# A change to a kernel

A Trainium2 kernel in raw Bass. Each change is traced through the code before it is run; then its result is given, and at the end why.

## The inputs

From the reference program:

~~~python
kernel_name = 'mk_perceiver_d1_seqx_r4_dd0b7d'
~~~

The reference program's inputs, by name, type and shape:

~~~text
x: float32 [16, 64, 256]
ctx_1024: float32 [16, 1601, 256]
L0_xattn_Wq: float32 [256, 512]
L0_xattn_Wk: float32 [256, 512]
L0_xattn_Wv: float32 [256, 512]
L0_xattn_Wo: float32 [512, 256]
L0_xattn_bo: float32 [256]
L0_attn_Wq: float32 [256, 256]
L0_attn_bq: float32 [256]
L0_attn_Wk: float32 [256, 256]
L0_attn_bk: float32 [256]
L0_attn_Wv: float32 [256, 256]
L0_attn_bv: float32 [256]
L0_attn_Wo: float32 [256, 256]
L0_attn_bo: float32 [256]
L0_ffn_w_gate: float32 [1024, 256]
L0_ffn_w_up: float32 [1024, 256]
L0_ffn_w_down: float32 [256, 1024]
~~~

## The kernel

This version passes the check below. Parts that the changes do not touch are left out, as marked.

~~~python
from contextlib import ExitStack
import concourse.bass as bass
from concourse import mybir
F32 = mybir.dt.float32
F32R = mybir.dt.float32r
BF16 = mybir.dt.bfloat16
ACT = mybir.ActivationFunctionType
ALU = mybir.AluOpType
AX = mybir.AxisListType
P = 128
BANK = 512
ROUND = 1.5 * 2.0 ** 23
MASKED = -1e30
def perceiver_layer(nc, a, out):
    NB, S, D = a["x"].shape
    M = a["ctx_nat"].shape[1]
    HID = a["xWq"].shape[1]
    DH = 64
    NH = HID // DH
    SCALE = DH ** -0.5
    KD = D // P
    NJ = NH // 2
    NQ = NH * S
    NT = -(-M // P)
# ... lines 25 to 29 left out
    ROWS = NB * S
# ... lines 31 to 33 left out
    AH, AD = 16, D // 16
    HO = P // AD
    F = a["w_gate"].shape[1]
    FT = F // P
# ... lines 38 to 41 left out
    with ExitStack() as ctx:
# ... lines 43 to 46 left out
        halves = [ctx.enter_context(nc.psum_tensor(name, [P, 4, BANK], F32)) for name in ("low", "high")]
# ... lines 48 to 77 left out
        rinv = sb("rinv", [P, NJ, 2, S])
# ... lines 79 to 87 left out
        xnT, wq = (prob1[:, at:at + KD * n].rearrange("p (k r) -> p k r", k=KD)
                   for at, n in ((RT * D, ROWS), (RT * D + KD * ROWS, HID)))
# ... lines 90 to 95 left out
        causal2 = sb("causal2", [P, 2, S])
        causal = sb("causal", [P, S], BF16)
# ... lines 98 to 113 left out
        def in_prob(half, at, n):
            return (prob0, prob1)[half][:, at:at + 2 * n].rearrange("p (t d) -> p t d", t=2)
        x_a, xn_a = in_prob(1, 0, D), in_prob(1, 2 * D, D)
        at = 4 * D
        q_sb = in_prob(1, at, KD * P).rearrange("p t (o r) -> p t o r", o=KD)
        at += 2 * KD * P
        k2 = in_prob(1, at, 4 * P).rearrange("p t (o b j k) -> p t o b j k", o=KD, b=2, j=2)
        at += 8 * P
        pT = in_prob(1, at, AH * S).rearrange("p t (g r) -> p t g r", g=FT)
        at += 2 * AH * S
        soft = in_prob(1, at, AH * S)
        assert at + 2 * AH * S <= NT * NQ
# ... lines 126 to 129 left out
        cn_hi_f = cn_hi[:, :, :].rearrange("p t d -> p (t d)")
        cn_lo_f = cn_lo[:, :, :].rearrange("p t d -> p (t d)")
        def pair_parts(at, n, w):
            return tuple(f[:, at:at + n * w].rearrange("p (k r) -> p k r", k=n) for f in (cn_hi_f, cn_lo_f))
        h_in = pair_parts(0, NJ, PW)
        xT = pair_parts(NJ * PW, KD, PW)
        oT = pair_parts((NJ + KD) * PW, KD, PW)
        raw_n_f = raw_n[:, :, :, :].rearrange("p a t d -> p (a t d)")
        VC = 2 * AD + 2
        VW = 4 * FT * VC
        v_blk = raw_n_f[:, 0:VW].rearrange("p (t b g c) -> p t b g c", t=2, b=2, g=FT)
        o_sb = raw_n_f[:, VW:VW + 2 * D].rearrange("p (t d) -> p t d", t=2)
        at = VW + 2 * D
        bo2_bc = raw_n_f[:, at:at + D]
        hqT = raw_t[:, :, :, :].rearrange("p a k n -> p a (k n)").bitcast(BF16)[:, :, 0:F]
        a_ps, f_ps = ps[0:4], ps[4:8]
        a_all, f_all = halves
        nmax_a = sb("nmax_a", [P, 2, AH])
        rinv_a = sb("rinv_a", [P, 2, AH])
        stats_p = sb("stats_p", [P, 2, 2, 6])
        mv_p = sb("mv_p", [P, 2, 2, 2])
        var_p = sb("var_p", [P, 2, 2])
        rstd_p = sb("rstd_p", [P, 2, 2])
        spare = sb("spare", [P, 4])
        (amax, aclip, ainv, ascale, a2, c_h, hmax, hraw, habs, hinv, hscale, out_k) = (
            sb(name, [P, 2]) for name in ("amax", "aclip", "ainv", "ascale", "a2", "c_h", "hmax", "hraw", "habs", "hinv",
                                          "hscale", "out_k"))
        wkT = prob0[:, 8 * NQ:8 * NQ + NJ * D].rearrange("p (k n) -> p k n", k=NJ)
        wv = prob0[:, 10 * NQ:10 * NQ + KD * HID].rearrange("p (k n) -> p k n", k=KD)
        ld_x = [sem(f"ld_x{h}") for h in range(2)]
        ld_wq = sem("ld_wq")
        ld_wk = sem("ld_wk")
        ld_w = sem("ld_w")
        ld_t = [sem(f"ld_t{i}") for i in range(2)]
        ld_n = [sem(f"ld_n{i}") for i in range(2)]
        stored = sem("stored")
        ident_ok = sem("ident_ok")
        pads_ok = sem("pads_ok")
        ln_v = sem("ln_v")
        ln_p = sem("ln_p")
        xn_ok = sem("xn_ok")
        xt_ok = sem("xt_ok")
        xt_out = sem("xt_out")
        q_ok = sem("q_ok")
        q_out = sem("q_out")
        qs_hi_ok = sem("qs_hi_ok")
        qs_ok = sem("qs_ok")
        qp_ok = sem("qp_ok")
        qp_hi_ok = sem("qp_hi_ok")
        qp_lo_ok = sem("qp_lo_ok")
        t_hi_ok = sem("t_hi_ok")
        t_lo_ok = sem("t_lo_ok")
        n_hi_ok = sem("n_hi_ok")
        n_lo_ok = sem("n_lo_ok")
        score_ok = sem("score_ok")
        raw_ok = sem("raw_ok")
        bank_free = sem("bank_free")
        top_turned = sem("top_turned")
        row_top_ok = sem("row_top_ok")
        max_ok = sem("max_ok")
        shift_ok = sem("shift_ok")
        exp_ok = sem("exp_ok")
        pt_hi_ok = sem("pt_hi_ok")
        pt_lo_ok = sem("pt_lo_ok")
        pv_ok = sem("pv_ok")
        added = sem("added")
        sum_hi_ok = sem("sum_hi_ok")
        sum_lo_ok = sem("sum_lo_ok")
        sums_ok = sem("sums_ok")
        rinv_ok = sem("rinv_ok")
        acc_hi_ok = sem("acc_hi_ok")
        acc_lo_ok = sem("acc_lo_ok")
        w_hi_ok = sem("w_hi_ok")
        w_lo_ok = sem("w_lo_ok")
        ot_ok = sem("ot_ok")
        heads_ok = sem("heads_ok")
        T = {name: sem("t_" + name) for name in (
            "heads_hi", "heads_lo", "y1", "x1", "stats1", "mv1", "var1", "rstd1", "xn1", "xt", "xt_hi", "xt_lo",
            "k_ps", "q_ps", "v_ps", "k2", "q_sb", "v_sb", "score", "smax", "shifted", "exp",
            "turned", "turned_out", "pv", "rinv", "o", "ot", "ot_hi", "ot_lo", "y2", "bias",
            "x2", "kept", "stats2", "mv2", "var2", "rstd2", "xn2", "amax", "aclip", "ainv", "ascale",
            "xround", "xqt", "xqt_out", "gate", "up", "relu", "relu2", "hid", "hmax", "a2", "c", "hraw", "habs",
            "hinv", "hscale", "out_k", "hround", "ht", "ht_out", "y3", "x3")}
        ld_sq = [sem(f"ld_sq{n}") for n in range(3)]
        ld_f = [sem(f"ld_f{n}") for n in range(3)]
        ld_b = sem("ld_b")
        ld_bo2 = sem("ld_bo2")
        biasq_ok = sem("biasq_ok")
        own2_ok = sem("own2_ok")
        biask_ok = sem("biask_ok")
        sq_hi_ok = sem("sq_hi_ok")
        sq_lo_ok = sem("sq_lo_ok")
        zero_v = sem("zero_v")
        masks_ok = sem("masks_ok")
        sides_ok = sem("sides_ok")
        causal_ok = sem("causal_ok")
        wabs_ok = sem("wabs_ok")
        wsum_ok = sem("wsum_ok")
        wtotal_ok = sem("wtotal_ok")
        wmean_ok = sem("wmean_ok")
        wscale_ok = sem("wscale_ok")
        wclip_ok = sem("wclip_ok")
        wround_ok = sem("wround_ok")
        wq8_ok = sem("wq8_ok")
        hidk_ok = sem("hidk_ok")
        bo_ok = sem("bo_ok")
        def is_last(p):
            return isinstance(p, int) and p == RT // 2 - 1
        PAIRS = NB // 2
        def q_bank(h, j):
            return acc_ps[j] if h == 1 else acc_ps[2 + j % 2]
        def starts(b):
            return isinstance(b, int) and b == 0
        def more_than_one(b):
            return not (isinstance(b, int) and b < 2)
        NF = 2 * KD
        NA = NT - 1
        LEAD = 4
        EVEN = [[("score", 1, t + LEAD, t)] for t in range(9)] + [[("fold", k, h, 9 + 2 * k + h) for h in range(2)]
                                                                   for k in range(KD)] + [
            [("score", 2, 0, 13)], [("score", 2, 1, 14)]]
        ODD = [[("score", 1, 2, 15)], [("score", 1, 3, 16)], [("score", 1, 4, 17)],
               [("score", 1, 5, 18), ("score", 1, 6, 19)], [("score", 1, 7, 20)], [("score", 1, 8, 21)],
               [("score", 1, 9, 22), ("score", 1, 10, 23)], [("score", 1, 11, 24)], [("score", 1, 12, 25)]] + [
            [("score", 2, u, 26 + u)] for u in range(LEAD)]
        USES = 30
        BEFORE = NT + LEAD
        def used(pair, i):
            return pair * USES + (BEFORE + i)
        def bank(i):
            return score_ps[(BEFORE + i) % 2]
        def pieces(par, t, more, last):
            out = []
            for kind, x, y, i in (EVEN, ODD)[par][t]:
                if kind == "fold" and more or kind == "score" and (more or par == 0 and x == 1 and last):
                    out.append((kind, x, y, i))
            return out
        y_first = [ps[0], None, ps[1], None]
        x_first = ps[1]
        last_pair = [b[:, :].rearrange("p (j b r) -> p j b r", j=2, b=2) for b in (acc_ps[1], acc_ps[3])]
        loop_pair = [b[:, :].rearrange("p (j b r) -> p j b r", j=2, b=2) for b in (acc_ps[3], acc_ps[2])]
        block = ctx.enter_context(nc.Block())
        def cols(t):
            return P if t < NT - 1 else LAST
        def home(par, t):
            i = NT * par + t
            return i % 3 if i < 2 * NT - 8 else (i - (2 * NT - 8)) % 4
        @block.sync
        def _(sp):
            def load_t(b, c):
                lo, hi = CH[c]
                sp.dma_start(raw_t[:, c % 2, :, 0:hi - lo],
                             a["ctx_t"][b, :, lo:hi].rearrange("(k p) m -> p k m", p=P)).then_inc(ld_t[c % 2], 16)
            def load_n(b, g):
                lo, hi = GR[g]
                if hi < NT:
                    sp.dma_start(raw_n[:, g % 2, :, :],
# ... lines 287 to 375 left out
        def _(pool):
# ... lines 377 to 392 left out
            def split_p(b, par, t):
                n, at = cols(t), home(par, t)
                pool.wait_ge(pt_hi_ok, b * NT + (t + 1))
                pool.tensor_tensor(pt_lo[0:n, at, :], prob[0:n, par, t, :], pt_hi[0:n, at, :].bitcast(F32),
# ... lines 397 to 405 left out
            def place_q(pair):
                pool.wait_ge(qs_hi_ok, pair + 1)
                pool.tensor_tensor(qs_lo, heads[:, :, bass.ds(pair * 2 * S, 2 * S)], qs_hi.bitcast(F32), ALU.subtract
# ... lines 409 to 428 left out
            for h in range(2):
                here = slice(h * RT // 2, (h + 1) * RT // 2)
# ... lines 431 to 440 left out
            pool.affine_select(out=causal2[:, :, :], in_=causal2[:, :, :], compare_op=ALU.is_ge, fill=MASKED,
                               base=0, pattern=[[-S, 2], [-1, S]], channel_multiplier=1).then_inc(masks_ok, 1)
            pool.affine_select(out=own[:, :], in_=own[:, :], compare_op=ALU.is_ge, fill=0.0,
                               base=0, pattern=[[-AD, HO]], channel_multiplier=1).then_inc(masks_ok, 1)
            pool.wait_ge(masks_ok, 5)
            pool.affine_select(out=own[:, :], in_=own[:, :], compare_op=ALU.is_ge, fill=0.0,
                               base=AD - 1, pattern=[[AD, HO]], channel_multiplier=-1).then_inc(masks_ok, 1)
            pool.wait_ge(xn_ok, RT)
            pool.wait_ge(ld_w, 32)
            pool.tensor_tensor(xs[:, :, :], xs[:, :, :], bo_bc.unsqueeze(1).broadcast_to([P, RT, D]),
                               ALU.add).then_inc(bo_ok, 1)
# ... lines 452 to 465 left out
            for h in range(2):
                pool.memset(v_blk[h * S:(h + 1) * S, :, :, :, 2 * AD + h:2 * AD + h + 1], 1.0).then_inc(zero_v, 1)
# ... lines 468 to 471 left out
            def add_bias(p):
# ... lines 473 to 476 left out
                pool.tensor_tensor(x_f, x_a, bo2_bc.unsqueeze(1).broadcast_to([P, 2, D]), ALU.add
# ... lines 478 to 492 left out
        def _(act):
# ... lines 494 to 533 left out
            def place_q(pair):
                if not starts(pair):
                    act.wait_ge(ot_ok, pair * 2 - 2)
                act.activation(qs_hi, heads[:, :, bass.ds(pair * 2 * S, 2 * S)], ACT.Copy).then_inc(qs_hi_ok, 1)
# ... lines 538 to 546 left out
            def scale_bias():
                act.wait_ge(ld_b, 48)
                act.activation(bias_q[:, :], bias_qkv[:, 0, :], ACT.Copy, scale=AD ** -0.5).then_inc(biasq_ok, 1)
            def batch(b, par, pair, more, last=False):
                more_n = not (last and par == 1)
                for t in range(NT):
                    for kind, x, y, i in pieces(par, t, more, last):
                        if kind == "score":
# ... lines 555 to 645 left out
            def take_qk(p):
                act.wait_ge(T["k_ps"], p + 1)
                for o in range(KD):
                    for j in range(2):
                        act.activation(k2[:, :, o, :, j, :],
                                       a_ps[0][:, o * PW:(o + 1) * PW].rearrange("p (t b s) -> p t b s", t=2, b=2),
                                       ACT.Identity, bias=bias_k2[:, o, j:j + 1], scale=own2[:, j:j + 1]
                                       ).then_inc(T["k2"], 1)
                act.wait_ge(T["q_ps"], p + 1)
                for o in range(KD):
                    act.activation(q_sb[:, :, o, :], a_ps[2][:, o * PW:(o + 1) * PW].rearrange("p (t r) -> p t r", t=2),
                                   ACT.Identity, bias=bias_q[:, o:o + 1], scale=AD ** -0.5).then_inc(T["q_sb"], 1)
            def take_v(p):
                for t in range(2):
                    act.wait_ge(T["v_ps"], p * 2 + (t + 1))
                    for b in range(2):
                        for h in range(2):
                            act.activation(
                                v_blk[h * S:(h + 1) * S, t, b, :, h * AD:(h + 1) * AD],
                                a_ps[2 * t + 1][b * S:(b + 1) * S, 0:D].rearrange("p (g h d) -> p g h d", h=2, d=AD)[:, :, h, :],
                                ACT.Copy).then_inc(T["v_sb"], 1)
# ... lines 667 to 675 left out
            def exp_turn(p):
                for t in range(2):
                    act.wait_ge(T["shifted"], p * 2 + (t + 1))
                    act.activation(soft[:, t, :], soft[:, t, :], ACT.Exp).then_inc(T["exp"], 1)
                for t in range(2):
                    act.wait_ge(T["turned"], p * 2 + (t + 1))
                    act.activation(pT[:, t, :, :].rearrange("p (n g) r -> p n (g r)", n=2),
                                   a_all[:, 2 * t:2 * t + 2, :], ACT.Copy).then_inc(T["turned_out"], 1)
# ... lines 684 to 688 left out
            def split_o(p):
                act.wait_ge(T["ot"], p + 1)
                for k in range(KD):
                    act.activation(oT[0][:, k, :], a_ps[1][:, k * PW:(k + 1) * PW], ACT.Identity,
# ... lines 693 to 698 left out
            def step(pa, pf):
                if pa is not None:
                    if pf is not None:
                        split_x(pa, a_ps[2])
                    take_qk(pa)
                    take_v(pa)
                    if pf is None:
                        split_acc(NB - 1, 1, 1)
                if pa is not None and not is_last(pa):
                    heads_in(pa + 1)
                if pf is None:
                    round_weights(0)
                    round_weights(1)
                if pf is not None:
                    take_gate(pf)
                    square_gate(pf)
                if pa is not None:
                    exp_turn(pa)
                if pf is None:
                    round_weights(2)
                if pa is not None:
                    split_o(pa)
                if pf is not None:
# ... lines 722 to 729 left out
        def _(dve):
# ... lines 731 to 740 left out
            def row_max(b, from_):
                dve.wait_ge(top_turned, b + 1)
                dve.tensor_reduce(row_top[:, :], from_[:, :].rearrange("p (j m) -> p j m", j=NJ), AX.X, ALU.max
# ... lines 744 to 750 left out
            def add_p(b, par, t):
# ... lines 752 to 757 left out
                dve.tensor_tensor(p_sum[0:n, :], prob[0:n, par, 0, :] if t == 1 else p_sum[0:n, :], prob[0:n, par, t, :],
                                  ALU.add).then_inc(added, 1)
# ... lines 760 to 763 left out
            def invert(b, par, from_):
                dve.wait_ge(sums_ok, b + 1)
                dve.reciprocal(rinv[:, :, par, :], from_[:, 0:NJ * S].rearrange("p (j r) -> p j r", j=NJ)
                               ).then_inc(rinv_ok, 1)
            def place_q(pair):
                q = heads[:, :, bass.ds(pair * 2 * S, 2 * S)]
# ... lines 770 to 781 left out
            def take_heads(pair, m, from_):
                dve.wait_ge(ot_ok, pair * 2 + (m + 1))
                dve.wait_ge(rinv_ok, pair * 2 + 2)
                for h in range(2):
                    rows = slice(h * DH, (h + 1) * DH)
                    dve.tensor_tensor(heads[rows, 2 * m:2 * m + 2, bass.ds(pair * 2 * S, 2 * S)]
                                      .rearrange("p j (b q) -> p j b q", b=2),
                                      from_[rows, :, :, h * S:(h + 1) * S], rinv[rows, 2 * m:2 * m + 2, :, :],
# ... lines 790 to 794 left out
            W_SUM_AT = {7: (0, 0), 8: (0, 1), 12: (1, 0), NT + 1: (1, 1), NT + 4: (2, 0), NT + 7: (2, 1)}
            def key_masks():
                dve.wait_ge(masks_ok, 6)
                dve.tensor_reduce(own2[:, :], own[:, :].rearrange("p (a j) -> p j a", j=2), AX.X, ALU.add).then_inc(own2_ok, 1)
                for h in range(2):
                    dve.tensor_copy(causal[h * S:(h + 1) * S, :], causal2[h * S:(h + 1) * S, h, :]).then_inc(causal_ok, 1)
# ... lines 801 to 805 left out
            def statistics(n, stage, p, x):
# ... lines 807 to 814 left out
                dve.tensor_scalar(var_p[:, n, :], mv_p[:, n, :, 1], EPS, None, ALU.add).then_inc(T["var" + stage], 1)
# ... lines 816 to 820 left out
            def add_cross(p, banks=a_ps):
                if not starts(p):
                    dve.wait_ge(T["bias"], p)
                for t in range(2):
                    dve.wait_ge(T["y1"], p * 2 + (t + 1))
                    dve.tensor_tensor(x_a[:, t, :].unsqueeze(1), banks[2 * t][:, 0:D].unsqueeze(1),
                                      xs[:, bass.ds(p * 2 + t, 1), :], ALU.add).then_inc(T["x1"], 1)
# ... lines 828 to 831 left out
            def batch(b, par, pair, more, last=False):
                more_n = not (last and par == 1)
                for t in range(NT):
                    if t == 1 and not starts(b):
                        split_acc(b - 1, 1 - par, 0)
                    for kind, x, y, i in pieces(par, t, more, last):
                        if kind == "score":
# ... lines 839 to 858 left out
                    if last and NT * par + t in W_SUM_AT:
                        n, half = W_SUM_AT[NT * par + t]
                        dve.wait_ge(ld_f[n], 16)
                        dve.tensor_reduce(w_abs[:, n, half:half + 1], w_raw[n][:, half * F:(half + 1) * F], AX.X,
                                          ALU.add, apply_absolute_value=True).then_inc(wabs_ok, 1)
                    if last and par == 0 and t == 4:
                        key_masks()
                    if not more_n:
                        if t == 6:
                            heads_in(0)
                        if t == 8:
                            dve.wait_ge(bo_ok, 1)
                            add_cross(0, y_first)
                            statistics(0, "1", 0, x_a)
                        if t == 10:
                            normalise_rows(0, "1", 0, x_a, xn_a)
                        if t == NT - 1:
                            split_x(0, x_first)
                            dve.wait_ge(wsum_ok, 1)
                            dve.tensor_reduce(w_sum[:, :], score_ps[0][:, 0:6].rearrange("p (n h) -> p n h", h=2),
                                              AX.X, ALU.add).then_inc(wtotal_ok, 1)
                            dve.wait_ge(wtotal_ok, 1)
                            dve.tensor_scalar(w_mean[:, :], w_sum[:, :], 1.0 / (D * F), QEPS, ALU.mult, ALU.max
                                              ).then_inc(wmean_ok, 1)
                            dve.wait_ge(wmean_ok, 1)
                            dve.reciprocal(w_scale[:, :], w_mean[:, :]).then_inc(wscale_ok, 1)
            HR = RT // 2
            for h in range(2):
                rs = range(h * HR, (h + 1) * HR)
                dve.wait_ge(ld_x[h], 16)
                for r in rs:
                    dve.bn_stats(stats[:, r, :], xs[:, r, :]).then_inc(ln_v, 1)
                for r in rs:
                    dve.wait_ge(ln_v, h * (2 * HR + 1) + (r - h * HR + 1))
                    dve.bn_aggr(mv[:, r, :], stats[:, r, :]).then_inc(ln_v, 1)
                dve.wait_ge(ln_v, h * (2 * HR + 1) + 2 * HR)
                dve.tensor_scalar(veps[:, h * HR:(h + 1) * HR], mv[:, h * HR:(h + 1) * HR, 1], EPS, None, ALU.add
                                  ).then_inc(ln_v, 1)
            for h in range(2):
                dve.wait_ge(ln_p, h + 1)
                for r in range(h * HR, (h + 1) * HR):
                    dve.tensor_scalar(xn(r), xs[:, r, :], mv[:, r, 0:1], rstd[:, r:r + 1],
                                      ALU.subtract, ALU.mult).then_inc(xn_ok, 1)
            def split_w(i, w, hi, lo):
                dve.tensor_copy(hi[:, :, :], w).then_inc(w_hi_ok, 1)
                dve.wait_ge(w_hi_ok, i + 1)
                dve.tensor_tensor(lo[:, :, :], w, hi[:, :, :].bitcast(F32), ALU.subtract).then_inc(w_lo_ok, 1)
            dve.wait_ge(ld_wk, 16)
            split_w(0, wkT, wk_hi, wk_lo)
            dve.wait_ge(q_out, NJ)
            place_q(0)
            for k in range(KD):
                for h in range(2):
                    split_qp(0, k, h, acc_ps[2 * k + h]).then_inc(qp_lo_ok, 1)
            dve.wait_ge(ident_ok, 2)
            dve.tensor_copy(ident16[:, :], ident[:, :]).then_inc(ident_ok, 1)
            for u in range(NT):
                take_scores(0, 0, u, 0, u - BEFORE, score_ps[u % 2])
                if u == 2:
                    dve.wait_ge(ld_w, 32)
                    split_w(1, wv, wv_hi, wv_lo)
            row_max(0, move_ps)
            for u in range(LEAD):
                if u < 3:
                    shift(0, 0, u)
                take_scores(1, 1, u, 0, u - LEAD, score_ps[(NT + u) % 2])
            batch(0, 0, 0, True)
            batch(1, 1, 0, True)
            with dve.Fori(0, PAIRS - 2) as i:
                batch(i * 2 + 2, 0, i + 1, True)
                batch(i * 2 + 3, 1, i + 1, True)
            batch(NB - 2, 0, PAIRS - 1, False, True)
            batch(NB - 1, 1, PAIRS - 1, False, True)
            split_sum(NB - 1, 1)
            def weights_q(n):
                dve.wait_ge(wround_ok, n + 1)
                dve.tensor_scalar(w_q8[n], w_raw[n].rearrange("p (n c) -> p n c", n=NJ), ROUND - 1.0, ROUND, ALU.max, ALU.subtract).then_inc(wclip_ok, 1)
                dve.wait_ge(wclip_ok, n + 1)
                dve.tensor_scalar(w_q8[n], w_q8[n], 1.0, None, ALU.min).then_inc(wq8_ok, 1)
# ... lines 938 to 950 stand in the diff
                    sums = a_ps[2 * t][:, 0:FT * VC].rearrange("p (g c) -> p g c", c=VC)
                    dve.reciprocal(rinv_a[:, t, :].rearrange("p (g h) -> p g h", h=2),
                                   sums[:, :, 2 * AD:VC]).then_inc(T["rinv"], 1)
                    dve.wait_ge(T["rinv"], p * 2 + (t + 1))
                    dve.tensor_tensor(
                        o_sb[:, t, :].rearrange("p (g h d) -> p g h d", h=2, d=AD),
                        sums[:, :, 0:2 * AD].rearrange("p g (h d) -> p g h d", h=2),
                        rinv_a[:, t, :].rearrange("p (g h) -> p g h", h=2).unsqueeze(3).broadcast_to([P, FT, 2, AD]),
                        ALU.mult).then_inc(T["o"], 1)
            def split_o(p):
                dve.wait_ge(T["ot_hi"], p * 2 + 2)
                for k in range(KD):
                    dve.scalar_tensor_tensor(out=oT[1][:, k, :], in0=a_ps[1][:, k * PW:(k + 1) * PW],
                                             scalar=bias_qkv[:, 2, k:k + 1], in1=oT[0][:, k, :].bitcast(F32),
                                             op0=ALU.add, op1=ALU.subtract).then_inc(T["ot_lo"], 1)
            def add_attention(p):
                dve.wait_ge(T["bias"], p + 1)
                for t in range(2):
                    dve.wait_ge(T["y2"], p * 2 + (t + 1))
                    dve.tensor_tensor(x_f[:, t, :], a_ps[3 - 2 * t][:, 0:D], x_f[:, t, :], ALU.add).then_inc(T["x2"], 1)
            def take_xq(p):
                for t in range(2):
                    dve.wait_ge(T["xqt"], p * 2 + (t + 1))
                    dve.tensor_scalar(xqT[:, t, :], f_ps[2 * t + 1][:, 0:D], ROUND, None, ALU.subtract
                                      ).then_inc(T["xqt_out"], 1)
            def quantise_x(p):
                for t in range(2):
                    dve.wait_ge(T["xn2"], p * 2 + (t + 1))
                    dve.tensor_reduce(amax[:, t:t + 1], xn_f[:, t, :], AX.X, ALU.max, apply_absolute_value=True
                                      ).then_inc(T["amax"], 1)
                dve.wait_ge(T["amax"], p * 2 + 2)
                dve.tensor_scalar(aclip[:, :], amax[:, :], QEPS, None, ALU.max).then_inc(T["aclip"], 1)
                dve.wait_ge(T["aclip"], p + 1)
                dve.reciprocal(ainv[:, :], aclip[:, :]).then_inc(T["ainv"], 1)
                dve.wait_ge(T["ainv"], p + 1)
                dve.tensor_scalar(ascale[:, :], ainv[:, :], QMAX, None, ALU.mult).then_inc(T["ascale"], 1)
                dve.wait_ge(T["ascale"], p + 1)
                for t in range(2):
                    dve.tensor_scalar(xn_f[:, t, :], xn_f[:, t, :], ascale[:, t:t + 1], ROUND, ALU.mult, ALU.add
                                      ).then_inc(T["xround"], 1)
            def scale_of_hidden(p):
                dve.tensor_tensor(a2[:, :], aclip[:, :], aclip[:, :], ALU.mult).then_inc(T["a2"], 1)
                dve.wait_ge(T["a2"], p + 1)
                dve.scalar_tensor_tensor(out=c_h[:, :], in0=a2[:, :], scalar=hid_k[:, 1:2], in1=aclip[:, :],
                                         op0=ALU.mult, op1=ALU.mult).then_inc(T["c"], 1)
            def hidden(p):
                for t in range(2):
                    dve.wait_ge(T["relu2"], p * 2 + (t + 1))
                    dve.wait_ge(T["up"], p * 2 + (t + 1))
                    dve.tensor_tensor(hid[:, t, :].rearrange("p (o n) -> p o n", o=2), f_all[:, 2 * t:2 * t + 2, :],
                                      relu[:, t, :].rearrange("p (o n) -> p o n", o=2), ALU.mult).then_inc(T["hid"], 1)
                for t in range(2):
                    dve.wait_ge(T["hid"], p * 2 + (t + 1))
                    dve.tensor_reduce(hmax[:, t:t + 1], hid[:, t, :], AX.X, ALU.max, apply_absolute_value=True
                                      ).then_inc(T["hmax"], 1)
            def hidden_scales(p):
                dve.wait_ge(T["hmax"], p * 2 + 2)
                dve.wait_ge(T["c"], p + 1)
                dve.tensor_tensor(hraw[:, :], hmax[:, :], c_h[:, :], ALU.mult).then_inc(T["hraw"], 1)
                dve.wait_ge(T["hraw"], p + 1)
                dve.tensor_scalar(habs[:, :], hraw[:, :], QEPS, None, ALU.max).then_inc(T["habs"], 1)
                dve.wait_ge(T["habs"], p + 1)
                dve.reciprocal(hinv[:, :], habs[:, :]).then_inc(T["hinv"], 1)
                dve.wait_ge(T["hinv"], p + 1)
                dve.scalar_tensor_tensor(out=hscale[:, :], in0=hinv[:, :], scalar=QMAX, in1=c_h[:, :],
                                         op0=ALU.mult, op1=ALU.mult).then_inc(T["hscale"], 1)
                dve.tensor_scalar(out_k[:, :], habs[:, :], hid_k[:, 2:3], None, ALU.mult).then_inc(T["out_k"], 1)
            def add_ffn(p):
                dve.wait_ge(T["out_k"], p + 1)
                dve.wait_ge(T["kept"], p + 1)
                for t in range(2):
                    dve.wait_ge(T["y3"], p * 2 + (t + 1))
                    dve.scalar_tensor_tensor(out=xs[:, bass.ds(p * 2 + t, 1), :], in0=f_ps[2 * t + 1][:, 0:D].unsqueeze(1),
                                             scalar=out_k[:, t:t + 1], in1=xs[:, bass.ds(p * 2 + t, 1), :],
                                             op0=ALU.mult, op1=ALU.add).then_inc(T["x3"], 1)
            def step(pa, pf):
                if pf is not None:
                    normalise_rows(1, "2", pf, x_f, xn_f)
                    quantise_x(pf)
                if pf is not None:
                    take_xq(pf)
                    scale_of_hidden(pf)
                if pa is not None:
                    take_scores_a(pa)
                if pf is None:
# ... lines 1036 to 1041 left out
                if pf is not None:
                    hidden(pf)
                if pa is not None:
                    take_outputs(pa)
                if pf is None:
                    weights_q(1)
                if pf is not None:
                    hidden_scales(pf)
                if pa is not None:
                    split_o(pa)
                if pf is not None:
                    if pa is not None and not is_last(pa):
# ... lines 1054 to 1056 left out
                if pf is None:
                    split_x(pa + 1, a_ps[2])
                if pa is not None:
                    add_attention(pa)
                    statistics(1, "2", pa, x_f)
                    if pf is None:
                        dve.wait_ge(T["heads_lo"], 2)
                        weights_q(2)
                    if pf is not None and not is_last(pa):
                        split_x(pa + 1, a_ps[2])
                if pf is not None:
# ... lines 1068 to 1083 left out
        def _(pe):
            def fold_q(pair, k, banks):
                pe.wait_ge(qs_ok, pair + 1)
                for j in range(NJ):
                    for i, (w, q) in enumerate(((wk_hi, qs_hi), (wk_hi, qs_lo), (wk_lo, qs_hi))):
                        for h in range(2):
                            rows = slice(h * DH, (h + 1) * DH)
                            last = pe.matmul(banks[h][:, j * P:(j + 1) * P], w[rows, j, k * P:(k + 1) * P], q[rows, j, :],
# ... lines 1092 to 1108 left out
            def spread_max(b):
# ... lines 1110 to 1112 left out
                for j in range(NJ):
                    last = pe.transpose(max_ps[:, j * P:(j + 1) * P], row_top[:, j:j + 1].broadcast_to([P, P]), ident[:, :])
# ... lines 1115 to 1128 left out
            def sums(b, par, o):
                pe.wait_ge(sum_lo_ok, b + 1)
                pe.wait_ge(sides_ok, 1)
                for i, s in enumerate((sum_hi, sum_lo)):
                    for h in range(2):
                        last = pe.matmul(o[:, 0:NJ * S], sides[:, h * DH:h * DH + P],
# ... lines 1135 to 1154 left out
            def of_tile(t):
                return slice(t * P, (t + 1) * P)
            def cross_out(p, banks=a_ps):
# ... lines 1158 to 1160 left out
            def turn_x(p, o=a_ps[2]):
# ... lines 1162 to 1167 left out
            def batch(b, par, pair, more, last=False):
                more_n = not (last and par == 1)
                for t in range(NT):
# ... lines 1171 to 1192 left out
                    if t == 2 and not starts(b):
                        pe.wait_ge(acc_lo_ok, b * KD - 1)
                        sums(b - 1, 1 - par, acc_ps[2 - 2 * par])
# ... lines 1196 to 1228 left out
                        last = pe.matmul(q_bank(h, j)[:, :], wq[:, k, j * P:(j + 1) * P],
                                         xnT[:, k, h * BANK:(h + 1) * BANK], start=(k == 0), stop=(k == KD - 1))
                    last.then_inc(q_ok, 1)
            turn_rows(0)
            pe.wait_ge(ld_wq, 16)
            project_q(0, range(NJ))
            pe.wait_ge(w_lo_ok, 1)
            fold_q(0, 0, acc_ps[0:2])
            turn_rows(1)
            pe.wait_ge(q_out, NJ)
            fold_q(0, 1, acc_ps[2:4])
            pe.wait_ge(qp_lo_ok, NF)
            for u in range(NT):
                if u >= 2:
                    pe.wait_ge(bank_free, u - 1)
                scores(0, 0, u, score_ps[u % 2])
            project_q(1, (0, 1))
            pe.wait_ge(bank_free, NT)
            turn_top(0, move_ps)
            project_q(1, (2,))
            spread_max(0)
            project_q(1, (3,))
            for u in range(LEAD):
                pe.wait_ge(bank_free, NT + u - 1)
                scores(1, 1, u, score_ps[(NT + u) % 2])
            batch(0, 0, 0, True)
            batch(1, 1, 0, True)
            with pe.Fori(0, PAIRS - 2) as i:
                batch(i * 2 + 2, 0, i + 1, True)
                batch(i * 2 + 3, 1, i + 1, True)
            batch(NB - 2, 0, PAIRS - 1, False, True)
            batch(NB - 1, 1, PAIRS - 1, False, True)
            def qkv(p):
                pe.wait_ge(T["xt_lo"], p + 1)
                pe.wait_ge(sq_lo_ok, 3)
                for name, bank, (wh, wl) in (("k_ps", 0, AK), ("q_ps", 2, AQ)):
                    if starts(p):
                        pe.wait_ge(wtotal_ok if bank == 0 else sum_lo_ok, 1 if bank == 0 else NB)
                    first = True
                    for o in range(KD):
                        for n, (w, x_t) in enumerate(((wh, xT[0]), (wh, xT[1]), (wl, xT[0]))):
                            for k in range(KD):
                                last = pe.matmul(a_ps[bank][:, o * PW:(o + 1) * PW], w[k][:, o * P:(o + 1) * P],
                                                 x_t[:, k, :], start=first, stop=(n == 2 and k == KD - 1),
                                                 skip_group_check=True)
                                first = False
                    last.then_inc(T[name], 1)
                if starts(p):
                    pe.wait_ge(shift_ok, NB * NT)
                else:
                    pe.wait_ge(T["x2"], p * 2)
                for t in range(2):
                    project(a_ps[2 * t + 1][:, 0:D], xT, AV, KD, of_tile(t)).then_inc(T["v_ps"], 1)
            def turn_xq(p):
                for t in range(2):
                    pe.wait_ge(T["xround"], p * 2 + (t + 1))
                    for k in range(KD):
                        last = pe.transpose(f_ps[2 * t + 1][:, k * P:(k + 1) * P], xn_f[:, t, k * P:(k + 1) * P],
                                            ident[:, :])
                    last.then_inc(T["xqt"], 1)
            def inner(p, m, name, ts=(0, 1)):
                for t in ts:
                    if m == 0:
                        pe.wait_ge(T["xqt_out"], p * 2 + (t + 1))
                    else:
                        pe.wait_ge(T["relu"], p * 2 + (t + 1))
                    for o in range(2):
                        for k in range(KD):
                            last = pe.matmul(f_ps[2 * t + o][:, :], xqT[:, t, k * P:(k + 1) * P],
                                             w_q8[m][:, 2 * k + o, :], start=(k == 0), stop=(k == KD - 1))
                    last.then_inc(T[name], 1)
            def scores_a(p):
                pe.wait_ge(causal_ok, 2)
                pe.wait_ge(T["k2"], p * 4 + 4)
                pe.wait_ge(T["q_sb"], p * 2 + 2)
                pe.wait_ge(T["v_sb"], p * 8 + 8)
# ... lines 1305 to 1322 stand in the diff
                                            soft[:, t, g * P:(g + 1) * P], ident[:, :])
                    last.then_inc(T["turned"], 1)
            def values(p):
                for t in range(2):
                    pe.wait_ge(T["turned_out"], p * 2 + (t + 1))
                    for b in range(2):
                        for g in range(FT):
                            pair = g % KD * 4 + g // KD
                            last = pe.matmul(a_ps[2 * t][b * S:(b + 1) * S, pair * VC:(pair + 1) * VC],
                                             pT[:, t, g, b * S:(b + 1) * S], v_blk[:, t, b, pair, :],
                                             start=(g == 0), stop=True, skip_group_check=True)
                    last.then_inc(T["pv"], 1)
            def turn_o(p):
                pe.wait_ge(T["o"], p * 2 + 2)
                for t in range(2):
                    for k in range(KD):
                        last = pe.transpose(a_ps[1][:, k * PW + t * P:k * PW + (t + 1) * P],
                                            o_sb[:, t, k * P:(k + 1) * P], ident[:, :])
                last.then_inc(T["ot"], 1)
            def attention_out(p):
                pe.wait_ge(T["ot_lo"], p * 2 + 2)
                for t in range(2):
                    project(a_ps[3 - 2 * t][:, 0:D], oT, AO, KD, of_tile(t)).then_inc(T["y2"], 1)
            def turn_hq(p):
                for t in range(2):
                    pe.wait_ge(T["hround"], p * 2 + (t + 1))
                    for g in range(FT):
                        last = pe.transpose(f_ps[2 * t + g // 4][:, g % 4 * P:(g % 4 + 1) * P],
                                            hid[:, t, g * P:(g + 1) * P], ident[:, :])
                    last.then_inc(T["ht"], 1)
            def ffn_out(p):
                for t in range(2):
                    pe.wait_ge(T["ht_out"], p * 2 + (t + 1))
                    for g in range(FT):
                        last = pe.matmul(f_ps[2 * t + 1][:, 0:D], hqT[:, t, g * P:(g + 1) * P],
                                         w_q8[2][:, g // 2, g % 2 * D:(g % 2 + 1) * D], start=(g == 0), stop=(g == FT - 1))
                    last.then_inc(T["y3"], 1)
            def step(pa, pf):
                if pa is not None:
                    qkv(pa)
                if pf is None:
                    pe.wait_ge(acc_lo_ok, NB * KD - 1)
                    sums(NB - 1, 1, acc_ps[2])
                if pf is not None:
                    turn_xq(pf)
                    inner(pf, 0, "gate")
                if pa is not None:
                    scores_a(pa)
                if pf is None:
                    pe.wait_ge(rinv_ok, NB)
# ... lines 1373 to 1383 stand in the diff
                    if pf is None:
                        turn_x(pa + 1)
                    elif not is_last(pa):
                        cross_out(pa + 1)
                if pf is not None:
                    turn_hq(pf)
                if pa is not None:
                    attention_out(pa)
                    if pf is not None and not is_last(pa):
                        turn_x(pa + 1)
                if pf is not None:
                    ffn_out(pf)
            step(0, None)
            pe.wait_ge(wq8_ok, 3)
            pe.wait_ge(heads_ok, PAIRS * 4)
            with pe.Fori(0, RT // 2 - 2) as i:
                step(i + 1, i)
            step(RT // 2 - 1, RT // 2 - 2)
            step(None, RT // 2 - 1)
def kernel(**inputs):
    import numpy as np
    import concourse.bacc as bacc
    from concourse import mybir as _mybir
    from concourse.bass_utils import run_bass_kernel_spmd
    def arr(name):
        return np.asarray(inputs[name])
    laid = {
        "x": arr("x"),
        "ctx_nat": arr("ctx_1024"),
        "ctx_t": arr("ctx_1024").transpose(0, 2, 1),
        "xWq": arr("L0_xattn_Wq"),
        "xWkT": arr("L0_xattn_Wk").T,
        "xWv": arr("L0_xattn_Wv"),
        "xWo": arr("L0_xattn_Wo"),
        "xbo": arr("L0_xattn_bo"),
        "aWqT": arr("L0_attn_Wq").T,
        "aWkT": arr("L0_attn_Wk").T,
        "aWvT": arr("L0_attn_Wv").T,
        "aWoT": arr("L0_attn_Wo").T,
        "aBq": arr("L0_attn_bq").reshape(2, 128).T,
        "aBk": arr("L0_attn_bk").reshape(2, 128).T,
        "aBv": arr("L0_attn_bv").reshape(2, 128).T,
        "aBo": arr("L0_attn_bo"),
        "w_gate": arr("L0_ffn_w_gate").T,
        "w_up": arr("L0_ffn_w_up").T,
        "w_down": arr("L0_ffn_w_down").T,
    }
    nc = bacc.Bacc("TRN2", target_bir_lowering=False, num_devices=1, dynamic_dma_scratch_size=2048)
    arrays, args = {}, {}
    for name, value in laid.items():
        value = np.ascontiguousarray(value)
        arrays[f"in_{name}"] = value
        args[name] = nc.dram_tensor(f"in_{name}", value.shape, _mybir.dt.from_np(value.dtype), kind="ExternalInput").ap()
    out = nc.dram_tensor("out", laid["x"].shape, _mybir.dt.float32, kind="ExternalOutput").ap()
    perceiver_layer(nc, args, out)
    return run_bass_kernel_spmd(nc, [arrays], core_ids=[0]).results[0]["out"]
~~~

## The check

Each version is built for the chip and then run in the instruction-level simulator with its race detector on. The run must end, and the outputs must be finite and agree with the reference within bounds. A version can fail by a data race, a semaphore race, a deadlock, NaN or inf, wrong values, a read of memory that it has not written, or a refusal by the build. The simulator fills memory that was never written with NaN and refuses most reads of bytes that still belong to an earlier tile.

## Change 1, to the kernel above

~~~diff
--- before.py
+++ after.py
@@ -938,13 +938,13 @@
             def take_scores_a(p):
                 dve.wait_ge(T["score"], p + 1)
                 for t in range(2):
-                    sums = a_all[:, :, t * 2 * P:(t + 1) * 2 * P].rearrange("p a (h k) -> p a h k", k=S)
-                    dve.tensor_reduce(nmax_a[:, t, :].rearrange("p (a h) -> p a h", a=4), sums, AX.X, ALU.max, negate=True
+                    sums = a_all[:, 2 * t:2 * t + 2, :].rearrange("p n (h k) -> p n h k", k=S)
+                    dve.tensor_reduce(nmax_a[:, t, :].rearrange("p (n h) -> p n h", n=2), sums, AX.X, ALU.max, negate=True
                                       ).then_inc(T["smax"], 1)
                     dve.wait_ge(T["smax"], p * 2 + (t + 1))
-                    dve.tensor_tensor(soft[:, t, :].rearrange("p (a h k) -> p a h k", a=4, k=S), sums,
-                                      nmax_a[:, t, :].rearrange("p (a h) -> p a h", a=4).unsqueeze(3)
-                                      .broadcast_to([P, 4, 4, S]), ALU.add).then_inc(T["shifted"], 1)
+                    dve.tensor_tensor(soft[:, t, :].rearrange("p (n h k) -> p n h k", n=2, k=S), sums,
+                                      nmax_a[:, t, :].rearrange("p (n h) -> p n h", n=2).unsqueeze(3)
+                                      .broadcast_to([P, 2, AH // 2, S]), ALU.add).then_inc(T["shifted"], 1)
             def take_outputs(p):
                 for t in range(2):
                     dve.wait_ge(T["pv"], p * 2 + (t + 1))
@@ -1305,18 +1305,19 @@
                 for a in range(4):
                     pe.matmul(a_ps[a][:, :], ident16[:, :], causal[:, :].unsqueeze(1).broadcast_to([P, HO, S]),
                               start=True, stop=False, skip_group_check=True)
-                for t in range(2):
+                for turn in range(2):
                     for o in range(KD):
                         for b in range(2):
                             for a in range(4):
-                                rows = slice(a * 2 * AD, (a + 1) * 2 * AD)
-                                last = pe.matmul(a_ps[a][b * S:(b + 1) * S, (2 * t + o) * P:(2 * t + o + 1) * P],
+                                t = (a + turn) % 2
+                                rows, at = slice(a * 2 * AD, (a + 1) * 2 * AD), (a % 2 * KD + o) * P
+                                last = pe.matmul(a_ps[2 * t + a // 2][b * S:(b + 1) * S, at:at + P],
                                                  q_sb[rows, t, o, b * S:(b + 1) * S], k2[rows, t, o, b, :, :],
                                                  start=False, stop=True, skip_group_check=True)
                 last.then_inc(T["score"], 1)
             def turn_soft(p, ts):
-                pe.wait_ge(T["shifted"], p * 2 + 2)
                 for t in ts:
+                    pe.wait_ge(T["shifted"], p * 2 + (t + 1))
                     pe.wait_ge(T["exp"], p * 2 + (t + 1))
                     for g in range(FT):
                         last = pe.transpose(a_ps[2 * t + g // 4][:, g % 4 * P:(g % 4 + 1) * P],
@@ -1373,11 +1374,10 @@
                     cross_out(pa + 1, f_ps)
                     for m in range(2):
                         head_outputs(PAIRS - 1, m, last_pair[m])
-                for t in range(2):
-                    if pf is not None:
-                        inner(pf, 1, "up", (t,))
-                    if pa is not None:
-                        turn_soft(pa, (t,))
+                if pf is not None:
+                    inner(pf, 1, "up")
+                if pa is not None:
+                    turn_soft(pa, (0, 1))
                 if pa is not None:
                     values(pa)
                     turn_o(pa)
~~~

### Trace

1. Hunks in order.
 - `take_scores_a`: `sums` changes from 256 columns of all four banks to all of banks 2t and 2t+1; the views of `nmax_a` and `soft` are regrouped to n=2.
 - `scores_a`: the outer loop becomes `turn`, t = (a+turn)%2, and each product goes to bank 2t+a//2 at column (a%2*KD+o)*P. Operands `q_sb` and `k2` stay.
 - `turn_soft`: the wait on `shifted` drops from p*2+2 to p*2+(t+1).
 - `step` on the tensor queue: both `up` products come first, then both `turn_soft` calls.

2. Sizes. From the printed slices, S is 64 (`causal[h * S:(h + 1) * S]` over 128 rows), KD = 2, D = 256, AD = 16, HO = 8, FT = 8, AH = 16. A bank is 512 columns.

3. Does every score column get exactly one product?
 - turn 0: a=0 gives t=0, bank 0, columns 0 and 128 for o = 0, 1. a=1 gives t=1, bank 2, columns 256 and 384. a=2 gives t=0, bank 1, columns 0 and 128. a=3 gives t=1, bank 3, columns 256 and 384.
 - turn 1: a=0 gives t=1, bank 2, columns 0 and 128. a=1 gives t=0, bank 0, columns 256 and 384. a=2 gives t=1, bank 3, columns 0 and 128. a=3 gives t=0, bank 1, columns 256 and 384.
 Each bank's four 128-column blocks are filled once per b, with b=0 on partitions 0-63 and b=1 on 64-127. The total is 2*2*2*4 = 32 products, as before, and the top column is 384+128 = 512, inside the bank.

4. Is the mask still under every product? The four opening products use `start=True` over `a_ps[a][:, :]`, the broadcast of `causal` being 8*64 = 512 columns on all 128 partitions. This sets the written bits of each whole bank. All later products carry `start=False`, so they add. No `start=True` intervenes in the group, so the accumulation holds.

5. Does `soft` keep its column order? The old column for (a,o,j,k) was a*256 + o*128 + j*64 + k. The new one is n*512 + (a%2*2+o)*128 + j*64 + k with n = a//2, and (a//2)*512 + (a%2)*256 equals a*256. For a=3, o=1 both give 896. The 16 entries of `nmax_a` keep the order a*4+o*2+j. The consumers (`turn_soft` by g, `values` by pair) therefore see the old layout.

6. Are the vector operands legal? `sums` is [P,2,8,64], one PSUM tensor input over two banks; `hidden` already reads `f_all[:, 2 * t:2 * t + 2, :]` across two banks. The reduction writes [P,2,8]. The addition takes `nmax_a` from SBUF as [P,2,8] broadcast to [P,2,8,64], and `AH // 2` is 8. Three free dimensions each, and only one input is in PSUM. Shapes agree.

7. The lowered `shifted` wait: can a transpose overwrite scores still to be read? `turn_soft` for t=0 writes `a_ps[2 * t + g // 4]`, banks 0 and 1. With the new layout the only score reads of banks 0 and 1 are the t=0 reduction and addition, both done when `shifted` is 2p+1. The vector engine may then still be reading banks 2 and 3 for t=1, which are different banks from the ones written. For p=0 the waits are 1 and 2; for p=1 they are 3 and 4; for the last p, 2p+1 and 2p+2. A single engine increments this semaphore, in order, and each value waits for its own addition. Under the old layout this reduced wait would have raced, since t=1 lay in all four banks too; here the bank move is what licenses it.

8. `soft` itself: the exponential of t=0 is waited on through `exp` >= 2p+1 before the transposes read `soft[:, 0, :]`. The t=1 addition and exponential write the other half. No overlap.

9. Later users of those banks. The scalar copy of t=0 reads banks 0 and 1 after `turned` 2p+1, while the tensor queue transposes into banks 2 and 3 behind `exp` 2p+2, itself behind `shifted` 2p+2. `values` for t=0 writes bank 0 only after `turned_out` 2p+1; for t=1 it writes bank 2 after 2p+2. All are ordered.

10. Row tiles sharing a bank. Previously bank a belonged to row group a alone. Now bank 0 gets row group 0 in turn 0 and row group 1 in turn 1. The Trainium skill warns that two tensor writes from different row tiles into one bank and quadrant at the same time collide. Within each run of four over a, the banks are 0,2,1,3 in turn 0 and 2,0,3,1 in turn 1: all distinct. At the turn boundary, the closing run has b=1 (partitions 64-127) and the opening run b=0 (partitions 0-63): other quadrants. The nearest same-quadrant pair is a=1 of turn 0 (o=1, b=0, bank 2) and a=0 of turn 1 (o=0, b=0, bank 2), with six products between.

11. Does that distance order them? The skill says products start and complete in program order, so the later one cannot finish first, but starting order alone does not prove the earlier has drained. The new product reuses the array tile of row group 0, columns 0-63, whose previous product was issued one place before the a=1 product, so it starts near that product's end; six further issues lie between. The columns written are disjoint (256-511 against 0-255), so values cannot mix. A brief overlap on silicon is not excluded by a printed line; on an in-order queue it is unlikely. This remains the residual risk.

12. The reordered `step`. `inner(pf, 1, "up")` for t=1 waits on `relu` 2pf+2. The scalar queue runs `take_gate(pf)` and `square_gate(pf)` ahead of `exp_turn(pa)`, and their input `gate` is produced by the tensor queue before `scores_a`. The body of `take_gate` is left out, but the old code also needed `relu` 2pf+2 before the t=1 transposes. Could `relu` for t=1 need the t=0 transposes? The scalar engine reaches `exp_turn`, the only printed wait on `turned`, later, so no. The vector side runs `take_scores_a`, which waits only on `score` and its own count, then `hidden`, which waits on `up`; moving `up` earlier serves it sooner. No cycle forms.

13. Do the moved `up` products overwrite anything? They write `f_ps[2 * t + o]`, the same banks as the gate, behind the same `relu` wait; none of them is in `a_ps`. With `pf` None (first step) only the transposes run, after `cross_out` and `head_outputs` as before. With `pa` None (last step) only `up` runs.

14. Weighing. Layout, accumulation, waits and queue order close. The riskiest new access is the t=0 transpose into banks 0 and 1 while t=1 scores are still read; it closes with `pe.wait_ge(T["shifted"], p * 2 + (t + 1))` beside `sums = a_all[:, 2 * t:2 * t + 2, :]`. The remaining doubt is the row-tile change at the turn boundary, a possible bank conflict only. The forecast is a pass.

Verdict before the run: it passes the check (chance of passing: 77 in 100).

### Result

The version failed with a data race.

~~~text
PsumBankConflict: PSUM bank conflict (core 0): PE WRITE(low) and the earlier PE WRITE(low) both use PSUM bank 2, partitions 0-31, and nothing orders them: the earlier instruction is PE instruction #3351 and engine PE is only synchronized with PE instructions through #3333. PSUM collision: two Tensor Engine matmuls from different row tiles (stationary operands at SBUF partitions 32 and 0, tiling mode 32x64) write the same PSUM bank quadrant (partitions 0-63 and 0-63) without ordering. The PE array runs different row tiles of one tiling mode concurrently; on trn2 this is NRT error 1004 (PSUM_COLLISION) at 4 or more fp32 columns per matmul and silently wrong sums at 1-2 columns.
Prior Instruction I-4983 :  PE Matmult out=[dt.float32@low_set+1408:[[2048, 64], [1, 128]]] in=[dt.float32@prob_set+434944:[[13312, 32], [1, 128]], dt.float32@prob_set+434048:[[13312, 32], [1, 64]]] start_tensor_calc=False stop_tensor_calc=True tile_size=(32, 64) tile_position=(32, 0) 
Current Instruction I-4990 :  PE Matmult out=[dt.float32@low_set+1024:[[2048, 64], [1, 128]]] in=[dt.float32@prob_set+8704:[[13312, 32], [1, 128]], dt.float32@prob_set+7936:[[13312, 32], [1, 64]]] start_tensor_calc=False stop_tensor_calc=True tile_size=(32, 64) tile_position=(0, 0) 
~~~

## Trying a fix

Steps 10 and 11 named this pair: `a` 1 of turn 0 (I-4983, row tile 32, column 384) and `a` 0 of turn 1 (I-4990, row tile 0), both in bank 2. Queue order does not separate row tiles. A completion wait between turns covers all four banks.

~~~diff
--- before.py
+++ after.py
@@ -206,5 +206,5 @@
         T = {name: sem("t_" + name) for name in (
             "heads_hi", "heads_lo", "y1", "x1", "stats1", "mv1", "var1", "rstd1", "xn1", "xt", "xt_hi", "xt_lo",
-            "k_ps", "q_ps", "v_ps", "k2", "q_sb", "v_sb", "score", "smax", "shifted", "exp",
+            "k_ps", "q_ps", "v_ps", "k2", "q_sb", "v_sb", "half", "score", "smax", "shifted", "exp",
             "turned", "turned_out", "pv", "rinv", "o", "ot", "ot_hi", "ot_lo", "y2", "bias",
             "x2", "kept", "stats2", "mv2", "var2", "rstd2", "xn2", "amax", "aclip", "ainv", "ascale",
@@ -1307,4 +1307,6 @@
                               start=True, stop=False, skip_group_check=True)
                 for turn in range(2):
+                    if turn == 1:
+                        pe.wait_ge(T["half"], p + 1)
                     for o in range(KD):
                         for b in range(2):
@@ -1315,5 +1317,5 @@
                                                  q_sb[rows, t, o, b * S:(b + 1) * S], k2[rows, t, o, b, :, :],
                                                  start=False, stop=True, skip_group_check=True)
-                last.then_inc(T["score"], 1)
+                    last.then_inc(T["score"] if turn == 1 else T["half"], 1)
             def turn_soft(p, ts):
                 for t in ts:
~~~

The last product of turn 0 raises `half`, and matmuls complete in program order, so `p + 1` means all of turn 0 has landed before turn 1 writes any shared bank. Within a turn each bank keeps one row group. `score` still rises once per pair. The tensor queue waits only on its own earlier product, so no cycle arises. One more semaphore likely still fits. A later hidden fault in the reordered `step` is the main doubt. Chance of passing: 90 in 100.

The patched version passed the check.

The run confirms that one completion wait between the turns ends the conflict, and that nothing else in the change fails the check; it was not run on a chip. The patch cures the fault and keeps the new bank layout, the lowered `shifted` wait and the reordered `step`, though no run tested these hunks singly. It gives up the overlap of turn 0's last products with turn 1's first. No other printed place needs the same mending.

## Why change 1 failed

The rule that decides the case is on the Trainium skill's PSUM page: different row tiles may not access one bank at the same time, and software must order them. Before the change each bank of `scores_a` held the products of one row group, so no order between row groups was needed. A chip is exposed too: the page measured error 1004 at four or more columns, and these products have 128. Whether this pair overlaps in time there is not run.

The trace in hindsight. Step 11 let the pair go: "on an in-order queue it is unlikely". Six intervening products were taken as a separation. They are not an ordering: products start and complete in program order, yet row tiles run concurrently.

Counting tile positions would have shown it. With the first product of turn 0 as 0, products 9 to 16 occupy (32,0), (64,0), (96,0), (0,64), (32,64), (64,64), (96,64) and (0,0): eight distinct tiles. Step 11 itself observed that tile (0,0) was last used by product 8, one place before the a=1 product, product 9, so product 16 may start while product 9 is still running.

Its "values cannot mix", argued from disjoint columns, is also unsupported; the collision rule goes by bank and quadrant, not columns. The pair of step 10 is not the only one: a=3 of turn 0 and a=2 of turn 1 meet in bank 3 at the same distance of seven. Step 14 then wrote that queue order closes and ranked the t=0 transposes as the riskiest new access; queue order does not close this pair, and the row-tile change was the greater risk.

To carry over. When a change regroups tensor products whose stationary operands start at different row tiles, list each bank and quadrant with its row groups, and wherever the row group changes between products of one tiling mode require a wait or an explicit drain that proves the earlier product finished, unless one already stands between them, since issue distance between the products is no guarantee that the earlier one has finished when the later one writes.
